# A change to a kernel

A Trainium2 kernel in raw Bass. Each change is traced through the code before it is run; then its result is given, and at the end why.

## The inputs

From the reference program:

~~~python
kernel_name = 'mk_seq_postln_d1_jaxref_r4_a0f94d'
_drawn_inputs = setup_inputs
def setup_inputs(seed: int=0):
    np.random.seed(seed)
    _w = jnp.asarray
    def _L0_attn_setup():
        import math
        import jax, jax.numpy as jnp
        import numpy as np
        D = 256
        NH = 16
        DH = D // NH
        def _rope(q, k, base=10000.0):
            half = q.shape[-1] // 2
            freqs = jnp.arange(half, dtype=q.dtype) / half
            theta = 1.0 / base ** freqs
            t = jnp.arange(q.shape[-2], dtype=q.dtype)
            ang = t[:, None] * theta[None, :]
            cos = jnp.cos(ang)[None, None, :, :]
            sin = jnp.sin(ang)[None, None, :, :]
            def rot(x):
                x1, x2 = (x[..., :half], x[..., half:])
                return jnp.concatenate([x1 * cos - x2 * sin, x1 * sin + x2 * cos], axis=-1)
            return (rot(q), rot(k))
        key = jax.random.key(seed)
        k1, k2, k3 = jax.random.split(key, 3)
        x = jax.random.normal(k1, (2, 512, D), dtype=jnp.float32)
        s = 1.0 / math.sqrt(D)
        W_qkv = jax.random.normal(k2, (D, 3 * D), dtype=jnp.float32) * s
        W_o = jax.random.normal(k3, (D, D), dtype=jnp.float32) * s
        return {'x': x, 'W_qkv': W_qkv, 'W_o': W_o}
    _L0_attn_in = _L0_attn_setup()
    def _L0_ffn_setup():
        import jax, jax.numpy as jnp
        import numpy as np
        IN_DIM = 256
        OUT_DIM = 256
        NUM_EXPERTS = 8
        TOP_K = 2
        key = jax.random.key(seed)
        ks = jax.random.split(key, 5)
        s = 1.0 / np.sqrt(IN_DIM)
        x = jax.random.normal(ks[0], (4, 512, IN_DIM), dtype=jnp.float32)
        Wg = jax.random.uniform(ks[1], (IN_DIM, NUM_EXPERTS), jnp.float32, -s, s)
        bg = jnp.zeros((NUM_EXPERTS,), jnp.float32)
        We = jax.random.uniform(ks[2], (NUM_EXPERTS, OUT_DIM, IN_DIM), jnp.float32, -s, s)
        be = jax.random.uniform(ks[3], (NUM_EXPERTS, OUT_DIM), jnp.float32, -s, s)
        return {'x': x, 'Wg': Wg, 'bg': bg, 'We': We, 'be': be}
    _L0_ffn_in = _L0_ffn_setup()
    _d = {'L0_attn_x': _L0_attn_in['x'], 'L0_attn_W_qkv': _L0_attn_in['W_qkv'], 'L0_attn_W_o': _L0_attn_in['W_o'], 'L0_ffn_Wg': _L0_ffn_in['Wg'], 'L0_ffn_bg': _L0_ffn_in['bg'], 'L0_ffn_We': _L0_ffn_in['We'], 'L0_ffn_be': _L0_ffn_in['be']}
    _x0 = _d['L0_attn_x']
    _d['L0_attn_x'] = jax.random.normal(jax.random.fold_in(jax.random.key(seed), 1), (16, 1024, 256), dtype=_x0.dtype)
    del _x0
    return _d
def setup_inputs(seed=0):
    import zlib
    import numpy as np
    out = dict(_drawn_inputs(seed))
    spreads = {'L0_ffn_bg': (0.0, 0.1)}
    factors = {}
    for name, (base, spread) in spreads.items():
        noise = np.random.default_rng([zlib.crc32(name.encode()), seed]).standard_normal(out[name].shape)
        drawn = base * np.exp(spread * noise) if base else spread * noise
        out[name] = jnp.asarray(drawn.astype(out[name].dtype))
    for name, factor in factors.items():
        out[name] = (out[name] * factor).astype(out[name].dtype)
    return out
~~~

## The kernel

This version passes the check below. Parts that the changes do not touch are left out, as marked.

~~~python
from contextlib import ExitStack
import numpy as np
import concourse.bass as bass
from concourse import mybir
F32 = mybir.dt.float32
F32R = mybir.dt.float32r
BF16 = mybir.dt.bfloat16
I32 = mybir.dt.int32
ALU = mybir.AluOpType
ACT = mybir.ActivationFunctionType
AX = mybir.AxisListType
P = 128
B, T, D = 16, 1024, 256
NH = 16
DH = D // NH
NE = 8
TILES = T // P
CH = 512
KT = D // P
QUAD = 4
SLOTS = NH // QUAD
ITEMS = 12
ITEM = [(kb, qc) for qc in range(T // CH) for kb in range(CH // P * (qc + 1))]
HALF = P // DH
TERMS = ((0, 0), (0, 1), (1, 0), (1, 1), (0, 2), (2, 0))
ROWS = len(TERMS) * DH
MROWS = ROWS + 3
VW = DH + 1
VQ = TILES * QUAD * VW + 32 - VW
EPS = 1e-5
FAR = -1e38
SENTINEL = 3e38
MAGIC = 0x5F3759DF
NB = 3
DMA = 16
BITEM = [(qt, kc) for kc in range(T // CH) for qt in range(CH // P * kc, TILES)]
LOADS = 2 * len(TERMS) * DMA
W_LOADS = 9
CONST_P, CONST_V = 5, 4
SWAP = [(i // DH) * DH + (i + DH // 2) % DH for i in range(32)]
# ... lines 41 to 46 stand in the diff
    ahead = seg in ("pre", "first", "mid")
    attend = seg in ("first", "mid", "last")
    behind = seg in ("mid", "last", "post")
    at = [[] for _ in range(SLOTS * ITEMS)]
# ... lines 51 to 93 stand in the diff
            if s + 1 < SLOTS:
                at[ITEMS * s + ITEMS + 1].append(("YT", s, 1))
# ... lines 96 to 151 stand in the diff
    for seg in ("mid", "pre"):
        steps = [s for s in plan(seg) if s[0] in BANKED]
        for n, step in enumerate(steps):
            out["pre" if seg == "pre" else "run", step] = n % NB
    return out
BANK = banks()
def bank(seg, step):
    return BANK["pre" if seg == "pre" else "run", step]
def ledger():
    book = {}
    def add(name, seg, step):
        book.setdefault((name, seg), []).append(step)
    for seg in SEGMENTS:
        for step in plan(seg):
# ... lines 166 to 171 left out
                add(f"stack{stack_of(seg, step)}", seg, step)
            if step[0] == "MT":
                add(f"maxrow{stack_of(seg, step)}", seg, step)
            if step[0] == "XL":
                add(f"x_loaded{step[1] % 2}", seg, step)
            for _ in range(LINKS.get(step[0], 0)):
# ... lines 178 to 183 stand in the diff
def stack_of(seg, step):
    kind, s = step[:2]
    if seg == "pre" or kind == "ST":
        return s
    return (s + {"LOAD": 3, "B": 2, "MT": 2}[kind]) % SLOTS
BOOK = ledger()
class Count:
    def __init__(self, seg, turn=None):
        self.seg, self.turn = seg, turn
    def from_start(self, name, offset, per=1):
        n = offset
        for seg in SEGMENTS[:SEGMENTS.index(self.seg)]:
            n += len(BOOK.get((name, seg), ())) * (NMID if seg == "mid" else 1)
        stride = len(BOOK.get((name, self.seg), ())) * per
        return self.turn * stride + n * per if self.seg == "mid" else n * per
    def at(self, name, step, per=1):
        here = BOOK[name, self.seg]
        return self.from_start(name, len(here) - here[::-1].index(step), per)
    def below(self, name, step, back=1, per=1):
        here = BOOK[name, self.seg]
        return self.from_start(name, here.index(step) + 1 - back, per)
    def so_far(self, name, step, per=1):
        n = 0
        for other in plan(self.seg):
            if other == step:
                break
            n += other in BOOK.get((name, self.seg), ())
        return self.from_start(name, n, per)
    def prev(self, name, step, per=1):
        before = SEGMENTS[:SEGMENTS.index(self.seg)]
# ... lines 214 to 224 left out
def attention_moe_kernel(nc, x, w_qkv, w_o, w_gate, b_gate, w_exp, b_exp, rot_cos, rot_sin, out):
# ... lines 226 to 228 left out
    with ExitStack() as ctx:
        def sb(name, shape, dt=F32):
            return ctx.enter_context(nc.sbuf_tensor(name, shape, dt))
# ... lines 232 to 237 left out
        wgate = sb("wgate_sb", [P, KT, NE])
        wgate_hi = sb("wgate_hi", [P, KT, P], F32R)
        wgate_lo = sb("wgate_lo", [P, KT, P], F32R)
        bgate = sb("bgate_sb", [P, 1])
        cos = sb("cos_sb", [P, T])
# ... lines 243 to 255 stand in the diff
        v_now = sb("v_now", [P, SLOTS, VQ])
        maxima = sb("maxima", [P, 2, QUAD * TILES])
        maxima_hi = sb("maxima_hi", [P, 2, QUAD * TILES // 2])
        maxrow = sb("maxrow", [QUAD * TILES, 3, P], BF16)
        maxrow_err = sb("maxrow_err", [QUAD * TILES, P])
        weights = sb("weights", [P, 2, QUAD, CH])
# ... lines 262 to 268 stand in the diff
        newton = sb("newton", [P, 8, 4])
        newton_i = sb("newton_i", [P, 2, 4], I32)
        zT_hi = sb("zT_hi", [P, KT, CH], F32R)
        zT_lo = sb("zT_lo", [P, KT, CH], F32R)
        narrow = sb("narrow", [P, CH + D])
# ... lines 274 to 280 left out
        gate_e = sb("gate_e", [P, 4, NE])
        picked = sb("picked", [P, 4, NE])
        chosen = sb("chosen", [P, 4, NE])
        gate_sum = sb("gate_sum", [P, 2, 4])
        gates = sb("gates", [P, 4, NE])
# ... lines 286 to 294 stand in the diff
        def v_heads(buf, s):
            return buf[:, s, 0:TILES * QUAD * VW].rearrange("p (b h v) -> p b h v", b=TILES, h=QUAD)
        def filled(eng, c, step):
            b = bank(c.seg, step)
            eng.wait_ge(full[b], c.at(f"bank{b}", step))
        def emptied(eng, c, step, prev=False):
# ... lines 301 to 318 left out
        def _(sp):
            for dst, src in ((wqkv[:, :, :], w_qkv.rearrange("(k p) n -> p k n", p=P)),
# ... lines 321 to 327 left out
                sp.dma_start(dst, src).then_inc(S["w_loaded"], DMA)
            def wait_all(*waits):
                for n, (name, value) in enumerate(waits):
                    sp.wait_ge(S[name], value)
                    if n + 1 < len(waits):
                        sp.sem_inc(S["sp_waits"], 1)
            def work(c, batch, kind, *a):
                step = (kind, *a)
                if kind == "XL":
                    (j,) = a
                    if j >= 2:
                        emptied(sp, c, ("XT", j - 2))
# ... lines 340 to 347 stand in the diff
                        waits += [(f"stack{n}", c.from_start(f"stack{n}", 0, LOADS)) for n in ((0, 1), (2,))[s]]
                        if s == 1:
# ... lines 350 to 365 stand in the diff
                        waits.append(("scores_ready", c.from_start("scores_ready", 0)))
                    wait_all(*waits)
                    for t, parts_qk in enumerate(TERMS):
                        for which, stack in enumerate((q_stack, k_stack)):
                            src = scratch[which, parts_qk[which], QUAD * n:QUAD * (n + 1)]
                            sp.dma_start(stack[DH * t:DH * (t + 1), n, :, :], src.rearrange("h d t -> d h t")) \
                              .then_inc(S[f"stack{n}"], DMA)
                elif kind == "MT":
                    n = stack_of(c.seg, step)
                    sp.wait_ge(S["maxrows_ready"], c.at("maxrows_ready", step))
                    for part in range(3):
                        dst = q_stack[ROWS + part:ROWS + part + 1, n, :, :]
                        sp.dma_start(dst.rearrange("o h (t q) -> o (h t) q", q=P), maxrow[:, part, :]) \
                          .then_inc(S[f"maxrow{n}"], DMA)
                elif kind == "XR":
                    (g,) = a
                    sp.dma_start(z[:, g], x_d[batch - 1, :, 4 * g:4 * g + 4, :]).then_inc(S[f"resid_loaded{g}"], DMA)
                elif kind == "N2A":
                    (g,) = a
                    sp.wait_ge(S["normed"], c.at("normed", step))
                    sp.dma_start(out_d[batch - 1, :, 4 * g:4 * g + 4, :], z[:, g]).then_inc(S["stored"], DMA)
                elif kind == "END" and ("stored", c.seg) in BOOK:
                    sp.wait_ge(S["stored"], c.at("stored", ("N2A", 1), DMA))
                    sp.sem_inc(S["sp_waits"], 1)
            run(sp, work)
# ... lines 391 to 404 stand in the diff
            pool.wait_ge(S["w_loaded"], W_LOADS * DMA)
            pool.wait_ge(S["const_p"], CONST_P)
            def work(c, batch, kind, *a):
                step = (kind, *a)
                if kind == "ROPE":
                    s, k = a
                    x1, ch = rope[:, k % 2], k // 2
                    pool.wait_ge(S["swapped"], c.at("swapped", step))
                    pool.tensor_tensor(x1, x1, cos[:, ch * CH:(ch + 1) * CH], ALU.mult)
                    pool.tensor_tensor(rope_swap[:, :], rope_swap[:, :], sin[:, ch * CH:(ch + 1) * CH], ALU.mult) \
# ... lines 415 to 420 stand in the diff
                        if s < SLOTS - 1:
                            emptied(pool, c, ("VP", TILES // 2 - 1))
                        if c.seg != "pre":
                            pool.wait_ge(S["attended"], c.at("attended", ("PV", ITEMS * s + ITEMS - 1)))
                    pool.sem_inc(S["pool_waits"], 1)
                    pool.tensor_copy(v_heads(v_now, s), v_heads(v_next, s)).then_inc(S["values_copied"], 1)
            run(pool, work)
        @block.scalar
        def _(act):
            def work(c, batch, kind, *a):
                step = (kind, *a)
                b = bk[bank(c.seg, step)] if kind in BANKED else None
                fr = free[bank(c.seg, step)] if kind in BANKED else None
                if kind == "XT":
                    (j,) = a
                    filled(act, c, step)
                    act.activation(xT[:, :, 2 * P * j:2 * P * (j + 1)], b[:, :].rearrange("p (k n) -> p k n", k=KT),
                                   ACT.Copy).then_inc(fr, 1)
                elif kind == "QK":
# ... lines 440 to 447 stand in the diff
                    if j == 0 and c.seg == "pre":
                        act.wait_ge(S["const_p"], CONST_P)
                    if j == 0 and c.seg != "pre":
                        act.wait_ge(S["values_copied"], c.at("values_copied", ("VCOPY", SLOTS - 1)))
                    for tt in range(2):
                        kb = 2 * j + tt
                        dst = v_next[:, :, kb * QUAD * VW:(kb + 1) * QUAD * VW]
# ... lines 455 to 457 left out
                    last.then_inc(fr, 1)
                elif kind == "ST":
# ... lines 460 to 462 left out
                    if c.seg == "first" and n == 0 and p == 0:
                        act.wait_ge(S["w_split"], 1)
                    act.wait_ge(S["scores_ready"], c.at("scores_ready", step))
                    if p == 0:
                        if n >= 2:
                            act.wait_ge(S["attended"], c.at("attended", ("PV", n - 2)))
                        elif c.seg != "first":
                            act.wait_ge(S["attended"], c.from_start("attended", n))
                    act.activation(weights[:, n % 2, 2 * p:2 * p + 2, c0:CH], st[p][:, :, c0:CH], ACT.Exp,
                                   scale=DH ** -0.5).then_inc(S["weights_ready"], 1)
                elif kind == "YE":
                    s, qc = a
                    act.wait_ge(S["attended"], c.at("attended", ("PV", ITEMS * s + (3, ITEMS - 1)[qc])))
# ... lines 476 to 486 left out
                    act.activation(head_out[:, :], pv[:, :], ACT.Copy).then_inc(S["head_out_ready"], 1)
                elif kind == "HT":
                    g, kt = a
                    filled(act, c, step)
                    if g:
                        emptied(act, c, ("WO", 0, 1))
# ... lines 493 to 499 stand in the diff
                    last.then_inc(S["normed"], 1)
                elif kind == "ZT":
                    g, kt = a
                    filled(act, c, step)
                    if g:
                        emptied(act, c, ("MOE", 0, 3, NE // 2 - 1))
                    act.activation(zT_hi[:, kt], b[:, :], ACT.Copy).then_inc(S["hi_ready"], 1)
                elif kind == "GL":
                    filled(act, c, step)
                    act.activation(logitsT[:, :], b[0:NE, :], ACT.Identity, bias=bgate[0:NE, :]).then_inc(fr, 1)
# ... lines 510 to 512 left out
                elif kind == "GT":
# ... lines 514 to 517 left out
                    act.activation(gatesT[:, :], b[0:NE, :], ACT.Copy).then_inc(fr, 1)
            act.wait_ge(S["w_loaded"], W_LOADS * DMA)
            run(act, work)
        @block.vector
        def _(dve):
            linked = [0]
            def link(c, step, ins):
                if linked[0] is None or linked[1:] != [c.seg, step]:
                    linked[:] = [0, c.seg, step]
                linked[0] += 1
                ins.then_inc(S["link"], 1)
                here = BOOK["link", c.seg]
                dve.wait_ge(S["link"], c.from_start("link", here.index(step) + linked[0]))
            def hold():
                dve.sem_inc(S["dve_waits"], 1)
            dve.memset(q_stack[:, :, :, :], 0.0).then_inc(S["zeroed_v"], 1)
            dve.memset(k_stack[:, :, :, :], 0.0).then_inc(S["zeroed_v"], 1)
            dve.memset(wgate_hi[:, :, :].bitcast(F32), 0.0).then_inc(S["zeroed_v"], 1)
            dve.memset(wgate_lo[:, :, :].bitcast(F32), 0.0).then_inc(S["zeroed_v"], 1)
# ... lines 537 to 543 stand in the diff
            for kt in range(KT):
                w = weights[:, kt].rearrange("p a n -> p (a n)")
                dve.tensor_copy(wexp_hi[:, kt], w).then_inc(S["hi_split"], 1)
                dve.tensor_copy(wgate_hi[:, kt, 0:NE], wgate[:, kt]).then_inc(S["hi_split"], 1)
            dve.wait_ge(S["hi_split"], 2 * KT)
            for kt in range(KT):
                w = weights[:, kt].rearrange("p a n -> p (a n)")
                dve.tensor_tensor(wexp_lo[:, kt], w, wexp_hi[:, kt].bitcast(F32), ALU.subtract)
                last = dve.tensor_tensor(wgate_lo[:, kt, 0:NE], wgate[:, kt], wgate_hi[:, kt, 0:NE].bitcast(F32),
                                         ALU.subtract)
# ... lines 554 to 572 stand in the diff
                fr = free[bank(c.seg, step)] if kind in BANKED else None
                if kind == "B":
                    s, it, hh = a
                    qt, kc = BITEM[it]
                    w = min(CH, P * (qt + 1) - CH * kc)
# ... lines 578 to 591 stand in the diff
                        dve.wait_ge(S[f"maxrow{n}"], c.so_far(f"maxrow{n}", step, 3 * DMA))
                    src = b[0:QUAD * TILES, 0:P]
                    link(c, step, dve.tensor_copy(maxrow[:, 0], src))
                    dve.tensor_tensor(maxrow_err[:, :], src, maxrow[:, 0], ALU.subtract).then_inc(fr, 1)
                    emptied(dve, c, step)
                    link(c, step, dve.tensor_copy(maxrow[:, 1], maxrow_err[:, :]))
                    dve.tensor_tensor(maxrow[:, 2], maxrow_err[:, :], maxrow[:, 1], ALU.subtract) \
                        .then_inc(S["maxrows_ready"], 1)
                elif kind == "ROPE":
                    s, k = a
                    emptied(dve, c, ("QK", s, k))
                    if c.seg != "pre" or (s, k) > (0, 0):
# ... lines 604 to 619 stand in the diff
                    src = b[:, :].rearrange("p (t j r) -> p t j r", t=4, j=QUAD)
                    inv = sum_inv[:, :].rearrange("p (t j) -> p t j", t=4)
                    link(c, step, dve.reciprocal(inv, src[:, :, :, DH]))
                    if s == 0 and qc == 0 and c.seg != "first":
                        emptied(dve, c, ("HT", 1, 1))
                    dst = heads[:, 4 * qc:4 * qc + 4, s * QUAD * DH:(s + 1) * QUAD * DH]
                    dve.tensor_tensor(dst.rearrange("p t (j d) -> p t j d", j=QUAD), src[:, :, :, 0:DH],
                                      inv.unsqueeze(3).to_broadcast([P, 4, QUAD, DH]), ALU.mult).then_inc(fr, 1)
                elif kind == "WO":
                    g, tp = a
                    filled(dve, c, step)
                    if tp == 0:
                        dve.wait_ge(S[f"resid_loaded{g}"], c.at(f"resid_loaded{g}", ("XR", g), DMA))
                    zz = z[:, g, 2 * tp:2 * tp + 2]
                    dve.tensor_tensor(zz, b[:, :].rearrange("p (t d) -> p t d", t=2), zz, ALU.add).then_inc(fr, 1)
                    emptied(dve, c, step)
                    dve.bn_stats(stats[:, 2 * tp], z[:, g, 2 * tp])
                    link(c, step, dve.bn_stats(stats[:, 2 * tp + 1], z[:, g, 2 * tp + 1]))
# ... lines 638 to 648 stand in the diff
                    dve.tensor_tensor(zT_lo[:, kt], b[:, :], zT_hi[:, kt].bitcast(F32), ALU.subtract).then_inc(fr, 1)
                elif kind == "GLT":
                    filled(dve, c, step)
                    dve.tensor_copy(logits[:, :, 0:NE], b[:, 0:4 * NE].rearrange("p (t e) -> p t e", t=4)).then_inc(fr, 1)
                elif kind == "GA":
# ... lines 654 to 659 left out
                    dve.tensor_tensor(shift[:, :, :], logits[:, :, 0:NE], top[:, :, 0:1].to_broadcast([P, 4, NE]),
                                      ALU.subtract).then_inc(S["shifted"], 1)
# ... lines 662 to 666 left out
                elif kind == "GB":
                    link(c, step, dve.tensor_tensor(picked[:, :, :], left[:, :, 0:NE], logits[:, :, 0:NE], ALU.not_equal))
                    dve.wait_ge(S["gate_exp"], c.at("gate_exp", ("GA", a[0])))
# ... lines 670 to 675 left out
                elif kind == "BE":
                    g, tp = a
                    filled(dve, c, step)
                    zz = z[:, g, 2 * tp:2 * tp + 2]
                    dve.tensor_tensor(zz, b[:, :].rearrange("p (t d) -> p t d", t=2), zz, ALU.add).then_inc(fr, 1)
                elif kind == "MOE":
                    g, t, ch = a
# ... lines 683 to 685 left out
                    if t == 0 and ch == 0:
                        dve.wait_ge(S["gates_ready"], c.at("gates_ready", ("GB", g)))
                    link(c, step, dve.scalar_tensor_tensor(
                        out=acc, in0=b[:, 0:D], scalar=gates[:, t, 2 * ch:2 * ch + 1], in1=acc, op0=ALU.mult, op1=ALU.add))
                    dve.scalar_tensor_tensor(
                        out=acc, in0=b[:, D:2 * D], scalar=gates[:, t, 2 * ch + 1:2 * ch + 2], in1=acc,
                        op0=ALU.mult, op1=ALU.add).then_inc(fr, 1)
# ... lines 693 to 707 stand in the diff
            pe.wait_ge(S["w_split"], 1)
            pe.wait_ge(S["const_v"], CONST_V)
            def split_matmul(dst, lhs, rhs):
                pairs = [(i, j, kt) for i, j in ((0, 0), (0, 1), (1, 0)) for kt in range(KT)]
                for i, j, kt in pairs:
# ... lines 713 to 715 left out
            def work(c, batch, kind, *a):
                step = (kind, *a)
                if kind in BANKED:
                    nb = bank(c.seg, step)
                    b, fu = bk[nb], full[nb]
                def room():
                    if c.seg != "pre" or BOOK[f"bank{nb}", "pre"].index(step) > 0:
                        pe.wait_ge(free[nb], c.below(f"bank{nb}", step, 1))
                if kind == "XT":
                    (j,) = a
                    pe.wait_ge(S[f"x_loaded{j % 2}"], c.at(f"x_loaded{j % 2}", ("XL", j), DMA))
# ... lines 727 to 732 left out
                elif kind == "QK":
                    s, k = a
                    which, ch = k % 2, k // 2
# ... lines 736 to 741 left out
                    last.then_inc(fu, 1)
                elif kind == "VP":
# ... lines 744 to 750 left out
                    last.then_inc(fu, 1)
                elif kind == "B":
                    s, it, hh = a
                    n = stack_of(c.seg, step)
                    qt, kc = BITEM[it]
                    w = min(CH, P * (qt + 1) - CH * kc)
# ... lines 757 to 771 stand in the diff
                    n, p = a
                    s, it = divmod(n, ITEMS)
                    kb, qc = ITEM[it]
                    c0 = score_width(kb, qc)
                    if it == 0 and p == 0:
                        pe.wait_ge(S[f"maxrow{s}"], c.so_far(f"maxrow{s}", step, 3 * DMA))
                    if c.seg != "first" or n > 0:
                        pe.wait_ge(S["weights_ready"], c.below("weights_ready", step, 2))
                    diagonal = kb * P >= qc * CH
                    for i in range(2):
                        hh = 2 * p + i
# ... lines 783 to 787 left out
                elif kind == "PV":
                    (n,) = a
                    s, it = divmod(n, ITEMS)
                    kb, qc = ITEM[it]
                    c0 = score_width(kb, qc)
                    if it == 0:
                        pe.wait_ge(S["values_copied"], c.so_far("values_copied", step))
# ... lines 795 to 814 left out
                elif kind == "HT":
                    g, kt = a
# ... lines 817 to 821 left out
                elif kind == "WO":
                    g, tp = a
# ... lines 824 to 831 left out
                elif kind == "ZT":
                    g, kt = a
# ... lines 834 to 860 left out
                elif kind == "BE":
                    g, tp = a
# ... lines 863 to 869 left out
                elif kind == "MOE":
                    g, t, ch = a
# ... lines 872 to 875 left out
def rotation_tables():
    half = DH // 2
# ... lines 878 to 901 left out
~~~

## The check

Each version is built for the chip and then run in the instruction-level simulator with its race detector on. The run must end, and the outputs must be finite and agree with the reference within bounds. A version can fail by a data race, a semaphore race, a deadlock, NaN or inf, wrong values, a read of memory that it has not written, or a refusal by the build. The simulator fills memory that was never written with NaN and refuses most reads of bytes that still belong to an earlier tile. The race detector takes semaphore waits and drains, with what follows from them, as order. Queue order serves between TensorE's matmuls and transposes, except in the row-tile case below; on another engine it does not order a compute instruction's write after an earlier compute instruction's read, whatever the distance. It also counts as data races, when nothing orders them, two engines on one PSUM bank and 32-partition quadrant, reads included; two matmuls from different row tiles of one tiling mode into one bank and quadrant; and two Pool instructions in which different Q7 cores both read or both write the same 16 partitions, the cores being counted from each operand's start partition. A wait on an engine's compute instruction covers its earlier compute instructions. Most reads of SBUF or PSUM bytes last written under another tensor's name are refused, padding included.

## Change 1, to the kernel above

~~~diff
--- before.py
+++ after.py
@@ -41,6 +41,9 @@
 LAST_B = ("B", SLOTS - 1, ITEMS - 1, QUAD - 1)
 def score_width(kb, qc):
     return max(0, kb * P - qc * CH)
+PE_WORK = {"XT": 2, "QK": 8, "VP": 8, "ST": 2, "PV": 4, "YT": 2, "HT": 2, "WO": 8, "ZT": 2, "GL": 6, "GLT": 1,
+           "GT": 2, "BE": 4, "MOE": 6, "MT": 1}
+RSTD_STEPS = 13
 SEGMENTS = ("pre", "first", "mid", "last", "post")
 NMID = B - 2
 def plan(seg):
@@ -51,43 +54,52 @@
     if ahead and seg != "pre":
         at[0] += [("XL", 0), ("XL", 1)]
         at[1] += [("XT", 0), ("XL", 2), ("XT", 1), ("XL", 3)]
-        at[2] += [("XT", 2), ("XT", 3)]
+        at[2] += [("XT", 2)]
+        at[3] += [("XT", 3)]
         for s in range(NH // HALF):
             for k in range(4):
-                n = 3 + 14 * s + 2 * k
+                n = (3, 27)[s] + 2 * k
                 at[n].append(("QK", s, k))
                 at[n + 1].append(("ROPE", s, k))
-                at[n + 3].append(("SPLIT", s, k))
+                at[n + 2].append(("CAST", s, k, 0))
+                at[n + 3].append(("CAST", s, k, 1))
         for j in range(TILES // 2):
-            at[12 + j].append(("VP", j))
+            at[15 + 3 * j].append(("VP", j))
         for s in range(SLOTS - 1):
-            at[(18, 26, 38)[s]].append(("VCOPY", s))
+            at[(25, 26, 38)[s]].append(("VCOPY", s))
     if attend:
         at[2].append(("VCOPY", SLOTS - 1))
     if behind:
         at[1].append(("YT", SLOTS - 1, 1))
-        for g, (moe0, moe1) in enumerate(((13, 27), (34, 44))):
-            o = 3 + 2 * g
-            at[0].append(("XR", g))
-            at[o - 1] += [("HT", g, kt) for kt in range(KT)]
-            at[o] += [("WO", g, tp) for tp in range(2)]
-            at[o + 1].append(("N1", g))
-            at[o + 2].append(("N1A", g))
-            o3 = (6, 28)[g]
-            at[o3] += [("ZT", g, kt) for kt in range(KT)]
-            at[o3 + 1].append(("GL", g))
-            at[o3 + 2].append(("GLT", g))
-            at[o3 + 3].append(("GA", g))
-            at[o3 + 4].append(("GB", g))
-            at[o3 + 5].append(("GT", g))
-            at[o3 + 5] += [("BE", g, tp) for tp in range(2)] if g else []
-            if not g:
-                at[o3 + 6] += [("BE", g, tp) for tp in range(2)]
+        for g in range(2):
+            at[2].append(("XR", g))
+            for kt in range(KT):
+                at[3 + 2 * g].append(("HT", g, kt))
+            for tp in range(2):
+                at[(4, 6)[g] + tp].append(("WO", g, tp))
+            first = (6, 9)[g]
+            for i in range(RSTD_STEPS):
+                at[first + i // 5].append(("RS", 1, g, i))
+            at[first + 3].append(("N1A", g))
+            gate = (10, 29)[g]
+            at[gate] += [("ZT", g, kt) for kt in range(KT)]
+            at[gate + 1] += [("GL", g)]
+            at[gate + 2] += [("GLT", g), ("GA", g)]
+            at[gate + 3] += [("GB", g), ("GT", g)]
+            at[gate + 4] += [("BE", g, tp) for tp in range(2)]
+            moe0, moe1 = ((14, 29), (33, 46))[g]
             jobs = [("MOE", g, t, c) for t in range(4) for c in range(NE // 2)]
             for n, job in enumerate(jobs):
                 at[moe0 + n * (moe1 - moe0) // len(jobs)].append(job)
-            at[moe1 + 1].append(("N2", g))
-            at[moe1 + 2].append(("N2A", g))
+            second = (29, 46)[g]
+            if g == 0:
+                at[second].append(("N2", g))
+                for i in range(RSTD_STEPS):
+                    at[second + 1 + i // 5].append(("RS", 2, g, i))
+                at[second + 4].append(("N2A", g))
+            else:
+                at[second] += [("N2", g), *(("RS", 2, g, i) for i in range(5))]
+                at[second + 1] += [*(("RS", 2, g, i) for i in range(5, RSTD_STEPS)), ("N2A", g)]
     if attend:
         for s in range(SLOTS):
             at[ITEMS * s + 6].append(("YT", s, 0))
@@ -96,56 +108,62 @@
     bslots = {"pre": (), "first": (0, 1, 2, 3), "mid": (0, 1, 2, 3), "last": (0, 1), "post": ()}[seg]
     for s in bslots:
         if s < SLOTS - 1:
+            at[ITEMS * s + ITEMS].append(("MC", s))
             at[ITEMS * s + ITEMS + 1].append(("MT", s))
     if seg == "mid" or seg == "last":
+        at[0].append(("MC", SLOTS - 1))
         at[1].append(("MT", SLOTS - 1))
     out = []
     if seg == "pre":
         out += [("XL", 0), ("XL", 1), ("XT", 0), ("XL", 2), ("XT", 1), ("XL", 3), ("XT", 2), ("XT", 3)]
+        jobs = []
         for s in range(NH // HALF):
+            jobs += [("VP", 2 * s + j) for j in range(2)]
             for k in range(4):
-                out += [("QK", s, k), ("ROPE", s, k), ("SPLIT", s, k)]
+                jobs += [("QK", s, k), ("ROPE", s, k), ("CAST", s, k, 0), ("CAST", s, k, 1)]
             if s == 0:
-                out += [("LOAD", 0), ("LOAD", 1)]
-        out += [("VP", j) for j in range(TILES // 2)] + [("VCOPY", s) for s in range(SLOTS - 1)]
+                jobs += [("LOAD", 0), ("LOAD", 1)]
+        out += jobs
+        out += [("VCOPY", s) for s in range(SLOTS - 1)]
         out += [("LOAD", 2)]
         for s in range(2):
             out += [("B", s, it, hh) for it in range(ITEMS) for hh in range(QUAD)]
-            out += [("MT", s)]
+            out += [("MC", s), ("MT", s)]
         return out
     for n in range(SLOTS * ITEMS):
         s, it = divmod(n, ITEMS)
+        row = []
         if attend:
             if it == 2 and (ahead or s == 0):
-                out.append(("LOAD", s))
-            out.append(("ST", n, 0))
-            bj = [("B", s, it, hh) for hh in range(QUAD)] if s in bslots else []
-            out += bj[:2]
-            out.append(("ST", n, 1))
-        ex = at[n]
-        half = (len(ex) + 1) // 2
-        out += ex[:half]
-        if attend:
-            out += bj[2:]
-        out += ex[half:]
+                row.append(("LOAD", s))
+            row += [("ST", n, 0), ("ST", n, 1)]
+        row += at[n]
         if attend and n:
-            out += [("PV", n - 1)]
+            row += [("PV", n - 1)]
             if (n - 1) % ITEMS in (3, ITEMS - 1):
-                out.append(("YE", (n - 1) // ITEMS, int((n - 1) % ITEMS != 3)))
+                row.append(("YE", (n - 1) // ITEMS, int((n - 1) % ITEMS != 3)))
         if n == 0 and behind:
-            out += [("PV", SLOTS * ITEMS - 1), ("YE", SLOTS - 1, 1)]
+            row += [("PV", SLOTS * ITEMS - 1), ("YE", SLOTS - 1, 1)]
+        marks = [PE_WORK.get(step[0], 0) for step in row]
+        total, done, nb = sum(marks), 0, 0
+        for step, mark in zip(row, marks):
+            out.append(step)
+            done += mark
+            while attend and s in bslots and nb < QUAD and done * QUAD >= (nb + 0.7) * total:
+                out.append(("B", s, it, nb))
+                nb += 1
     return out
 BANKED = ("XT", "QK", "VP", "YT", "HT", "WO", "ZT", "GL", "GLT", "GT", "BE", "MOE", "B", "MT")
 COUNTED = {
     "scores_ready": ("ST",), "weights_ready": ("ST",), "attended": ("PV",), "head_out_ready": ("YE",),
-    "swapped": ("ROPE",), "rotated": ("ROPE",), "parts_ready": ("SPLIT",), "parts_stored": ("SPLIT",),
-    "values_copied": ("VCOPY",), "maxima_ready": ("MT",), "maxrows_ready": ("MT",),
-    "stats_ready": ("N1", "N2"), "normed": ("N1A", "N2A"), "hi_ready": ("ZT",),
+    "swapped": ("ROPE",), "rotated": ("ROPE",), "cast": ("CAST",),
+    "values_copied": ("VCOPY",), "maxima_ready": ("MC",), "maxrows_ready": ("MT",),
+    "summed": ("N2",), "root": ("RS",), "normed": ("N1A", "N2A"), "hi_ready": ("ZT",),
     "shifted": ("GA",), "gate_exp": ("GA",), "gates_ready": ("GB",),
     "stored": ("N2A",),
 }
 LINKS = {
-    "SPLIT": 3, "YT": 1, "WO": 2, "N1": 12, "N2": 14, "MT": 2, "GA": 3, "GB": 4, "MOE": 1,
+    "YT": 1, "WO": 2, "N2": 1, "MT": 2, "GA": 3, "GB": 4, "MOE": 1,
 }
 def banks():
     out = {}
@@ -178,6 +196,11 @@
                 add("link", seg, step)
             if step[0] == "XR":
                 add(f"resid_loaded{step[1]}", seg, step)
+            if step[0] == "CAST" and not step[3]:
+                add("rest_ready", seg, step)
+            if step[0] == "CAST" and step[3]:
+                add("parts_ready", seg, step)
+                add(f"parts_stored{step[2] % 2}", seg, step)
             if step[0] == "ROPE":
                 add("turning", seg, step)
     return book
@@ -243,13 +266,13 @@
         sin = sb("sin_sb", [P, T])
         ident = sb("ident", [P, P])
         ident_bf = sb("ident_bf", [P, P], BF16)
-        far_qk = sb("far_qk", [P, P], BF16)
+        far_q = sb("far_q", [P, CH])
         far_kq = sb("far_kq", [P, P], BF16)
         x_in = sb("x_in", [P, 2, 2, D])
         xT = sb("xT", [P, KT, T])
         rope = sb("rope", [P, 2, CH])
         rope_swap = sb("rope_swap", [P, CH])
-        parts = sb("parts", [P, 3, CH], BF16)
+        parts = sb("parts", [P, 2, 3, CH], BF16)
         q_stack = sb("q_stack", [P, SLOTS, QUAD, T], BF16)
         k_stack = sb("k_stack", [P, SLOTS, QUAD, T], BF16)
         v_next = sb("v_next", [P, SLOTS, VQ])
@@ -262,7 +285,7 @@
         head_out = sb("head_out", [P, CH])
         sum_inv = sb("sum_inv", [P, 4 * QUAD])
         heads = sb("heads", [P, TILES, D])
-        headsT = sb("headsT", [P, KT, CH])
+        headsT = x_in.rearrange("p a t d -> p a (t d)")
         z = sb("z", [P, 2, 4, D])
         stats = sb("stats", [P, 4, 6])
         moments = sb("moments", [P, 2, 4, 2])
@@ -286,9 +309,9 @@
         st = [ctx.enter_context(nc.psum_tensor(f"scores{i}", [P, 2, CH], F32)) for i in range(2)]
         pv = ctx.enter_context(nc.psum_tensor("attend", [P, CH], F32))
         bk = [ctx.enter_context(nc.psum_tensor(f"bank{i}", [P, CH], F32)) for i in range(NB)]
-        names = [*COUNTED, "link", "turning", "sp_waits", "pool_waits", "dve_waits", "zeroed", "zeroed_v", "const_v", "const_p", "w_loaded", "hi_split", "w_split"]
+        names = [*COUNTED, "link", "rest_ready", "parts_ready", "turning", "sp_waits", "pool_waits", "dve_waits", "zeroed", "zeroed_v", "const_v", "const_p", "w_loaded", "hi_split", "w_split"]
         names += [f"{n}{i}" for n in ("stack", "maxrow") for i in range(SLOTS)]
-        names += [f"{n}{i}" for n in ("x_loaded", "resid_loaded") for i in range(2)]
+        names += [f"{n}{i}" for n in ("x_loaded", "resid_loaded", "parts_stored") for i in range(2)]
         S = {n: sem(n) for n in names}
         full = [sem(f"bank{i}_full") for i in range(NB)]
         free = [sem(f"bank{i}_free") for i in range(NB)]
@@ -340,8 +363,8 @@
                     nxt = batch if c.seg == "pre" else batch + 1
                     sp.dma_start(x_in[:, j % 2], x_d[nxt, :, 2 * j:2 * j + 2, :]) \
                       .then_inc(S[f"x_loaded{j % 2}"], DMA)
-                elif kind == "SPLIT":
-                    s, k = a
+                elif kind == "CAST" and a[2]:
+                    s, k, _ = a
                     which, ch = k % 2, k // 2
                     waits = [("parts_ready", c.at("parts_ready", step))]
                     if c.seg != "pre" and k == 0:
@@ -350,16 +373,16 @@
                             waits.append(("stack3", c.at("stack3", ("LOAD", 0), LOADS)))
                     wait_all(*waits)
                     dst = scratch[which].rearrange("a h d t -> (h d) a t")
-                    sp.dma_start(dst[s * P:(s + 1) * P, :, ch * CH:(ch + 1) * CH], parts[:, :, :]) \
-                      .then_inc(S["parts_stored"], DMA)
+                    sp.dma_start(dst[s * P:(s + 1) * P, :, ch * CH:(ch + 1) * CH], parts[:, k % 2]) \
+                      .then_inc(S[f"parts_stored{k % 2}"], DMA)
                 elif kind == "LOAD":
                     (s,) = a
                     n = stack_of(c.seg, step)
                     if c.seg != "pre" and s == 0:
-                        waits = [("parts_stored", c.from_start("parts_stored", 0, DMA))]
+                        waits = [(f"parts_stored{i}", c.from_start(f"parts_stored{i}", 0, DMA)) for i in range(2)]
                     else:
                         half = ((0, 0, 1) if c.seg == "pre" else (None, 0, 0, 1))[s]
-                        waits = [("parts_stored", c.at("parts_stored", ("SPLIT", half, 3), DMA))]
+                        waits = [(f"parts_stored{i}", c.at(f"parts_stored{i}", ("CAST", half, 2 + i, 1), DMA)) for i in range(2)]
                     if c.seg != "pre" and s > 0:
                         waits.append(("scores_ready", c.at("scores_ready", ("ST", ITEMS * s - 1, 1))))
                     elif c.seg in ("mid", "last"):
@@ -391,14 +414,14 @@
         @block.gpsimd
         def _(pool):
             pool.memset(ident[:, :], 0.0).then_inc(S["zeroed"], 1)
-            pool.memset(far_qk[:, :], 0.0).then_inc(S["zeroed"], 1)
+            pool.memset(far_q[:, :], 0.0).then_inc(S["zeroed"], 1)
             pool.memset(far_kq[:, :], 0.0).then_inc(S["zeroed"], 1)
             pool.memset(v_next[:, :, :], 1.0).then_inc(S["const_p"], 1)
             pool.memset(v_now[:, :, :], 1.0).then_inc(S["const_p"], 1)
             pool.wait_ge(S["zeroed"], 3)
             pool.affine_select(out=ident[:, :], in_=ident[:, :], compare_op=ALU.not_equal, fill=1.0, base=0,
                                pattern=[[-1, P]], channel_multiplier=1).then_inc(S["const_p"], 1)
-            pool.affine_select(out=far_qk[:, :], in_=far_qk[:, :], compare_op=ALU.is_ge, fill=FAR, base=0,
+            pool.affine_select(out=far_q[:, CH - P:], in_=far_q[:, CH - P:], compare_op=ALU.is_ge, fill=FAR, base=0,
                                pattern=[[-1, P]], channel_multiplier=1).then_inc(S["const_p"], 1)
             pool.affine_select(out=far_kq[:, :], in_=far_kq[:, :], compare_op=ALU.is_ge, fill=FAR, base=0,
                                pattern=[[1, P]], channel_multiplier=-1).then_inc(S["const_p"], 1)
@@ -415,6 +438,15 @@
                         .then_inc(S["turning"], 1)
                     pool.wait_ge(S["turning"], c.at("turning", step))
                     pool.tensor_tensor(x1, x1, rope_swap[:, :], ALU.add).then_inc(S["rotated"], 1)
+                elif kind == "CAST":
+                    s, k, n = a
+                    x1 = rope[:, k % 2]
+                    pool.wait_ge(S["cast"], c.at("cast", step))
+                    if n == 0:
+                        pool.tensor_tensor(x1, x1, parts[:, k % 2, 0], ALU.subtract).then_inc(S["rest_ready"], 1)
+                    else:
+                        pool.tensor_tensor(parts[:, k % 2, 2], x1, parts[:, k % 2, 1], ALU.subtract) \
+                            .then_inc(S["parts_ready"], 1)
                 elif kind == "VCOPY":
                     (s,) = a
                     if c.seg != "first" or s < SLOTS - 1:
@@ -440,8 +472,17 @@
                     s, k = a
                     filled(act, c, step)
                     if c.seg != "pre" or (s, k) > (0, 1):
-                        act.wait_ge(S["parts_ready"], c.below("parts_ready", ("SPLIT", s, k), 2))
+                        act.wait_ge(S["parts_ready"], c.below("parts_ready", ("CAST", s, k, 1), 2))
                     act.activation(rope[:, k % 2], b[:, :], ACT.Copy).then_inc(fr, 1)
+                elif kind == "CAST":
+                    s, k, n = a
+                    if n:
+                        act.wait_ge(S["rest_ready"], c.at("rest_ready", ("CAST", s, k, 0)))
+                    else:
+                        act.wait_ge(S["rotated"], c.at("rotated", ("ROPE", s, k)))
+                        if c.seg != "pre" or (s, k) > (0, 1):
+                            act.wait_ge(S[f"parts_stored{k % 2}"], c.below(f"parts_stored{k % 2}", ("CAST", s, k, 1), 1, DMA))
+                    act.activation(parts[:, k % 2, n], rope[:, k % 2], ACT.Copy).then_inc(S["cast"], 1)
                 elif kind == "VP":
                     (j,) = a
                     filled(act, c, step)
@@ -493,7 +534,7 @@
                     act.activation(headsT[:, kt], b[:, :], ACT.Copy).then_inc(fr, 1)
                 elif kind in ("N1A", "N2A"):
                     (g,) = a
-                    act.wait_ge(S["stats_ready"], c.at("stats_ready", (kind[:2], g)))
+                    act.wait_ge(S["root"], c.at("root", ("RS", int(kind[1]), g, RSTD_STEPS - 1)))
                     for t in range(4):
                         last = act.activation(z[:, g, t], z[:, g, t], ACT.Identity, bias=newton[:, 7, t:t + 1],
                                               scale=newton[:, 6, t:t + 1])
@@ -537,7 +578,7 @@
             dve.memset(logits[:, :, NE:], SENTINEL).then_inc(S["const_v"], 1)
             dve.memset(taken[:, :, :], SENTINEL).then_inc(S["const_v"], 1)
             dve.wait_ge(S["zeroed_v"], 4)
-            dve.memset(k_stack[ROWS:MROWS, :, :, :], 1.0).then_inc(S["const_v"], 1)
+            dve.memset(k_stack[ROWS:MROWS, :, :, :], -1.0).then_inc(S["const_v"], 1)
             dve.wait_ge(S["const_p"], CONST_P)
             dve.tensor_copy(ident_bf[:, :], ident[:, :]).then_inc(S["const_v"], 1)
             dve.wait_ge(S["w_loaded"], W_LOADS * DMA)
@@ -554,19 +595,24 @@
             last.then_inc(S["w_split"], 1)
             dve.wait_ge(S["w_split"], 1)
             dve.wait_ge(S["const_v"], CONST_V)
-            def rstd(c, step, g):
-                v, y, t, u = newton[:, 0], newton[:, 1], newton[:, 2], newton[:, 3]
-                link(c, step, dve.tensor_scalar(v, moments[:, g, :, 1], EPS, None, ALU.add))
-                link(c, step, dve.tensor_scalar(newton_i[:, 0], v.bitcast(I32), 1, None, ALU.logical_shift_right))
-                link(c, step, dve.tensor_scalar(y.bitcast(I32), newton_i[:, 0], -1.0, float(MAGIC), ALU.mult, ALU.add))
-                for n in range(3):
-                    link(c, step, dve.scalar_tensor_tensor(out=t, in0=y, scalar=-0.5, in1=y, op0=ALU.mult, op1=ALU.mult))
-                    link(c, step, dve.tensor_tensor(u, t, v, ALU.mult))
-                    dst = newton[:, 6] if n == 2 else newton[:, 4 + n]
-                    link(c, step, dve.scalar_tensor_tensor(out=dst, in0=u, scalar=1.5, in1=y, op0=ALU.add, op1=ALU.mult))
-                    y = dst
-                dve.scalar_tensor_tensor(out=newton[:, 7], in0=moments[:, g, :, 0], scalar=-1.0, in1=newton[:, 6],
-                                         op0=ALU.mult, op1=ALU.mult).then_inc(S["stats_ready"], 1)
+            def rstd_step(g, i):
+                v, t, u = newton[:, 0], newton[:, 2], newton[:, 3]
+                ys = [newton[:, 1], newton[:, 4], newton[:, 5], newton[:, 6]]
+                if i == 0:
+                    return dve.tensor_scalar(v, moments[:, g, :, 1], EPS, None, ALU.add)
+                if i == 1:
+                    return dve.tensor_scalar(newton_i[:, 0], v.bitcast(I32), 1, None, ALU.logical_shift_right)
+                if i == 2:
+                    return dve.tensor_scalar(ys[0].bitcast(I32), newton_i[:, 0], -1.0, float(MAGIC), ALU.mult, ALU.add)
+                if i == RSTD_STEPS - 1:
+                    return dve.scalar_tensor_tensor(out=newton[:, 7], in0=moments[:, g, :, 0], scalar=-1.0, in1=ys[3],
+                                                    op0=ALU.mult, op1=ALU.mult)
+                n, part = divmod(i - 3, 3)
+                if part == 0:
+                    return dve.scalar_tensor_tensor(out=t, in0=ys[n], scalar=-0.5, in1=ys[n], op0=ALU.mult, op1=ALU.mult)
+                if part == 1:
+                    return dve.tensor_tensor(u, t, v, ALU.mult)
+                return dve.scalar_tensor_tensor(out=ys[n + 1], in0=u, scalar=1.5, in1=ys[n], op0=ALU.add, op1=ALU.mult)
             def work(c, batch, kind, *a):
                 step = (kind, *a)
                 b = bk[bank(c.seg, step)] if kind in BANKED else None
@@ -578,14 +624,21 @@
                     filled(dve, c, step)
                     dst = (maxima[:, s % 2, hh * TILES + qt:hh * TILES + qt + 1] if kc == 0 else
                            maxima_hi[:, s % 2, hh * 4 + qt - 4:hh * 4 + qt - 3])
-                    dve.tensor_reduce(dst, b[:, 0:w], AX.X, ALU.max, negate=True).then_inc(fr, 1)
-                elif kind == "MT":
+                    if qt // 4 == kc:
+                        hold()
+                        dve.tensor_tensor_reduce(out=b[:, 0:w], in0=b[:, 0:w], in1=far_q[:, CH - w:CH], scale=1.0,
+                                                 scalar=-SENTINEL, op0=ALU.add, op1=ALU.max, accum_out=dst).then_inc(fr, 1)
+                    else:
+                        dve.tensor_reduce(dst, b[:, 0:w], AX.X, ALU.max).then_inc(fr, 1)
+                elif kind == "MC":
                     (s,) = a
                     last_b = ("B", s, ITEMS - 1, QUAD - 1)
                     emptied(dve, c, last_b, prev=s == SLOTS - 1 and c.seg != "pre")
                     m = maxima[:, s % 2].rearrange("p (h t) -> p h t", h=QUAD)[:, :, 4:TILES]
-                    dve.tensor_tensor(m, m, maxima_hi[:, s % 2].rearrange("p (h t) -> p h t", h=QUAD), ALU.min) \
+                    dve.tensor_tensor(m, m, maxima_hi[:, s % 2].rearrange("p (h t) -> p h t", h=QUAD), ALU.max) \
                         .then_inc(S["maxima_ready"], 1)
+                elif kind == "MT":
+                    (s,) = a
                     filled(dve, c, step)
                     n = (stack_of(c.seg, step) - 1) % SLOTS
                     if c.seg != "pre" or s > 0:
@@ -604,16 +657,6 @@
                         dve.wait_ge(S["rotated"], c.below("rotated", step, 1))
                     hold()
                     dve.stream_shuffle(rope_swap[:, :], rope[:, k % 2], SWAP).then_inc(S["swapped"], 1)
-                elif kind == "SPLIT":
-                    s, k = a
-                    x1 = rope[:, k % 2]
-                    dve.wait_ge(S["rotated"], c.at("rotated", ("ROPE", s, k)))
-                    if c.seg != "pre" or (s, k) > (0, 0):
-                        dve.wait_ge(S["parts_stored"], c.below("parts_stored", step, 1, DMA))
-                    link(c, step, dve.tensor_copy(parts[:, 0], x1))
-                    link(c, step, dve.tensor_tensor(x1, x1, parts[:, 0], ALU.subtract))
-                    link(c, step, dve.tensor_copy(parts[:, 1], x1))
-                    dve.tensor_tensor(parts[:, 2], x1, parts[:, 1], ALU.subtract).then_inc(S["parts_ready"], 1)
                 elif kind == "YT":
                     s, qc = a
                     filled(dve, c, step)
@@ -638,11 +681,15 @@
                     hold()
                     dve.bn_aggr(moments[:, g, 2 * tp], stats[:, 2 * tp])
                     link(c, step, dve.bn_aggr(moments[:, g, 2 * tp + 1], stats[:, 2 * tp + 1]))
-                elif kind == "N1":
-                    (g,) = a
-                    if g:
-                        dve.wait_ge(S["normed"], c.at("normed", ("N1A", 0)))
-                    rstd(c, step, g)
+                elif kind == "RS":
+                    which, g, i = a
+                    if i:
+                        dve.wait_ge(S["root"], c.below("root", step, 1))
+                    elif which == 2:
+                        dve.wait_ge(S["summed"], c.at("summed", ("N2", g)))
+                    if i == 0 and (which, g) != (1, 0):
+                        dve.wait_ge(S["normed"], c.so_far("normed", step))
+                    rstd_step(g, i).then_inc(S["root"], 1)
                 elif kind == "ZT":
                     g, kt = a
                     dve.wait_ge(S["hi_ready"], c.at("hi_ready", step))
@@ -693,15 +740,13 @@
                 elif kind == "N2":
                     (g,) = a
                     emptied(dve, c, ("MOE", g, 3, NE // 2 - 1))
-                    dve.wait_ge(S["normed"], c.below("normed", ("N2A", g), 1))
                     for t in range(3):
                         dve.bn_stats(stats[:, t], z[:, g, t])
                     link(c, step, dve.bn_stats(stats[:, 3], z[:, g, 3]))
                     hold()
                     for t in range(3):
                         dve.bn_aggr(moments[:, g, t], stats[:, t])
-                    link(c, step, dve.bn_aggr(moments[:, g, 3], stats[:, 3]))
-                    rstd(c, step, g)
+                    dve.bn_aggr(moments[:, g, 3], stats[:, 3]).then_inc(S["summed"], 1)
             run(dve, work)
         @block.tensor
         def _(pe):
@@ -757,15 +802,11 @@
                     if it == 0 and hh == 0:
                         pe.wait_ge(S[f"stack{n}"], c.so_far(f"stack{n}", step, LOADS))
                     room()
-                    diagonal = qt // 4 == kc
-                    last = pe.matmul(b[:, 0:w], q_stack[0:ROWS, n, hh, qt * P:(qt + 1) * P],
-                                     k_stack[0:ROWS, n, hh, kc * CH:kc * CH + w], start=True, stop=not diagonal)
-                    if diagonal:
-                        last = pe.matmul(b[:, w - P:w], ident_bf[:, :], far_qk[:, :], start=False, stop=True)
-                    last.then_inc(fu, 1)
+                    pe.matmul(b[:, 0:w], q_stack[0:ROWS, n, hh, qt * P:(qt + 1) * P],
+                              k_stack[0:ROWS, n, hh, kc * CH:kc * CH + w], start=True, stop=True).then_inc(fu, 1)
                 elif kind == "MT":
                     (s,) = a
-                    pe.wait_ge(S["maxima_ready"], c.at("maxima_ready", step))
+                    pe.wait_ge(S["maxima_ready"], c.at("maxima_ready", ("MC", s)))
                     room()
                     pe.transpose(b[0:QUAD * TILES, 0:P], maxima[:, s % 2, :], ident[:, :]).then_inc(fu, 1)
                 elif kind == "ST":
~~~

### Trace

1. Hunks in order.
 - PE_WORK, RSTD_STEPS: new constants.
 - plan: moves XT, QK, ROPE, VP, VCOPY, XR, HT, WO, the gate and MOE rows. SPLIT becomes CAST(s,k,0/1), N1 becomes RS steps, MC is cut from MT, and B is placed by PE work.
 - COUNTED, LINKS, ledger: adds cast, rest_ready, summed, root, parts_stored0/1.
 - Buffers: far_qk becomes far_q [P,512] F32, parts is doubled, headsT becomes a view of x_in.
 - SP: CAST store, LOAD waits.
 - Pool: far_q set-up, CAST subtractions.
 - ACT: QK wait, CAST copies, N1A/N2A wait on root.
 - DVE: k_stack rows become -1, rstd_step, B by `tensor_tensor_reduce`, MC, RS, N2 shortened; SPLIT and N1 go.
 - PE: B is one matmul; MT waits on MC.

2. B placement. `done * QUAD >= (nb + 0.7) * total`: every attend row has two ST, so total >= 4. At the row's end 4*total >= 3.7*total, so all four B of the row come out. B(0,11,3) is in row 11 and MC(0) in row 12. Every printed wait met below names a step earlier in the plan, or an earlier engine of the same step.

3. CAST data. ACT n=0 waits `rotated` at ROPE and writes parts[:,k%2,0]. Pool waits `cast`, subtracts into rope and raises rest_ready. ACT n=1 waits rest_ready and writes part 1. Pool waits `cast` again, writes part 2 and raises parts_ready, and SP stores. A chain of semaphores orders every access. These are the same three bf16 residuals as before, and Pool touches SBUF only.

4. CAST reuse. For QK(0,2), index 2, `below(..., 2)` gives 1, so CAST(0,0,1) has read rope[:,0]. In mid, CAST(0,0,1) is row 6 and QK(0,2) row 7. For index 0 the value reaches CAST(1,2,1) of the previous segment, the same parity. `parts_stored{k%2}` with back 1 waits for every earlier store of that half at 16 each, so two stores never share a semaphore in flight, the hazard the Trainium skill's DMA page warns of.

5. LOAD. `("CAST", half, 2 + i, 1)` is k=2 for parity 0 and k=3 for parity 1, the last of each. In mid CAST(0,3,1) is row 12 and LOAD(1) row 14; CAST(1,3,1) is row 36 and LOAD(3), which needs half 1, is row 38. Does a pre LOAD still follow DVE's zeroing of q_stack, now that DVE no longer splits? `stream_shuffle` on DVE raises swapped after those memsets, and swapped leads through rotated and cast to parts_stored. Closed.

6. headsT in x_in: [P,2,2,256] viewed as [P,2,512], both F32. HT(0) comes in row 3 after XT(3), which is appended first. ACT writes headsT after `filled`, and PE's HT transposes follow its XT reads in queue order, so x_in has been read. HT(1) in row 5 follows WO(0,1), and ACT does `emptied(act, c, ("WO", 0, 1))`. Next turn XL(0) and XL(1) have no wait of their own. SP has however waited at END for `stored`, after `normed` for N2A(1), which follows WO(1,1). Segment first uses no headsT. Closed.

7. VP(0) and VP(1) in pre now come directly after XT(3), before any QK. The VP body on PE is left out, so can VP(0) read xT too early? The pre banks are XT0..3 on 0,1,2,0, VP(0) on 1 and VP(1) on 2. If its body calls `room()`, as bank reuse needs, VP(0) waits for XT(1)'s release and VP(1) for XT(2)'s. ACT's later instruction covers its earlier ones, so xT columns 0-511 are written. VP(2) and VP(3) come after four QK. Mid has VP at rows 15, 18, 21, 24 and VCOPY(0) at 25, after VP(3); VCOPY(1) at 26 follows PV(23) of row 24.

8. far_q and B. Pool zeroes all 512 columns, zeroed reaches 3, and the select fills the last 128 with FAR where k > q. const_p still totals 5, and DVE waits for it. For qt=5, kc=1, w=256, `far_q[:, 256:512]` puts the triangle on the last block; qt=4 takes w=128. Operands: one PSUM input, one SBUF input, a 4-byte PSUM output, all starting at partition 0; this meets the one-PSUM-input rule of the Trainium skill's PSUM page. The release `fr` comes from this instruction, so PE's next matmul waits for the write to PSUM. The running maximum starts at -3e38, below every sum.

9. Sign. Maxima are now positive, merged with `ALU.max`, and k_stack rows 96-98 are -1, so ST still subtracts the maximum. const_v stays at 4, and LOAD writes only rows 0-95. The sentinel for the accumulator is finite.

10. MC/MT. MC(3) in mid row 0 uses maxima[:,1], while B(0) in rows 0-11 writes maxima[:,0]; MT(3) is row 1 and B(1) starts at row 12. PE waits maxima_ready at MC. B(2) reuses maxima[:,0] at row 24, after DVE's `filled` of MT(0) in row 13. maxima_hi goes with it.

11. RS. i=0..12: v, shift, guess, three Newton rounds at i=3..11, then the bias at 12; ys runs 1, 4, 5, 6 as before. Each i>0 waits for root of its predecessor. RS(1,1,0) in row 9 follows N1A(0), appended in the g=0 pass, and waits normed so_far. RS(2,0,0) waits summed and both N1A. RS(1,0,0) skips normed: could the previous turn's N2A(1) still read newton? WO(0,0) made DVE wait on resid_loaded0, whose DMA SP issued after waiting on that N2A. Closed.

12. moments, stats, z. The last WO `bn_aggr` is linked, and N2's last one raises summed, so N2 needs one link, as LINKS says. N2 dropping its normed wait is harmless, since it touches only z, stats and moments, and RS keeps that wait. MOE(0) ends in row 28 and N2(0) is row 29; MOE(1) ends in row 45 and N2(1) is row 46. XR at row 2 precedes WO at row 4 and follows END's `stored`.
 BE(0) and the first MOE share row 14, BE first. The wait between them would be in the left-out MOE lines; BE directly preceded MOE before as well, and its order is not changed here.

13. heads: HT(1,1) is row 5 and YT(0,0) is row 6, where DVE does `emptied(dve, c, ("HT", 1, 1))`. ZT(0) is row 10 after N1A(0) in row 9; ZT(1) in row 29 waits for the last MOE(0).

14. Space. far_q +1792, parts +3072, headsT -4096: +768 B per partition. The printed tensors plus likely sizes for wqkv, wo and the split experts come to about 206 KiB of the 208 KiB usable after the change. The total is not exact because some declarations are left out. The fold of headsT leaves growth small enough to be expected to fit.

15. Weighing. No fault was found. The riskiest new access is XL writing x_in over headsT, closed by END's wait on `stored` together with N2A's wait on `normed`. What remains is the build's view of `tensor_tensor_reduce`, the tight space, and the unseen VP and MOE lines. The forecast is that the version passes.

Verdict before the run: it passes the check (chance of passing: 82 in 100).

### Result

The version passed the check.

## Why change 1 passed

A near version failed with a semaphore race:

~~~text
SemaphoreRace: Activation (I-870) waits for semaphore $121 parts_stored >= 16, which can be met by SP (I-68) (incremented it to 16) and also by SP (I-70) (incremented it to 32): on hardware the wait may pass after either.
~~~

From that version to this one:

~~~diff
--- before.py
+++ after.py
@@ -201,5 +201,5 @@
             if step[0] == "CAST" and step[3]:
                 add("parts_ready", seg, step)
-                add("parts_stored", seg, step)
+                add(f"parts_stored{step[2] % 2}", seg, step)
             if step[0] == "ROPE":
                 add("turning", seg, step)
@@ -310,7 +310,7 @@
         pv = ctx.enter_context(nc.psum_tensor("attend", [P, CH], F32))
         bk = [ctx.enter_context(nc.psum_tensor(f"bank{i}", [P, CH], F32)) for i in range(NB)]
-        names = [*COUNTED, "link", "rest_ready", "parts_ready", "parts_stored", "turning", "sp_waits", "pool_waits", "dve_waits", "zeroed", "zeroed_v", "const_v", "const_p", "w_loaded", "hi_split", "w_split"]
+        names = [*COUNTED, "link", "rest_ready", "parts_ready", "turning", "sp_waits", "pool_waits", "dve_waits", "zeroed", "zeroed_v", "const_v", "const_p", "w_loaded", "hi_split", "w_split"]
         names += [f"{n}{i}" for n in ("stack", "maxrow") for i in range(SLOTS)]
-        names += [f"{n}{i}" for n in ("x_loaded", "resid_loaded") for i in range(2)]
+        names += [f"{n}{i}" for n in ("x_loaded", "resid_loaded", "parts_stored") for i in range(2)]
         S = {n: sem(n) for n in names}
         full = [sem(f"bank{i}_full") for i in range(NB)]
@@ -375,13 +375,13 @@
                     dst = scratch[which].rearrange("a h d t -> (h d) a t")
                     sp.dma_start(dst[s * P:(s + 1) * P, :, ch * CH:(ch + 1) * CH], parts[:, k % 2]) \
-                      .then_inc(S["parts_stored"], DMA)
+                      .then_inc(S[f"parts_stored{k % 2}"], DMA)
                 elif kind == "LOAD":
                     (s,) = a
                     n = stack_of(c.seg, step)
                     if c.seg != "pre" and s == 0:
-                        waits = [("parts_stored", c.from_start("parts_stored", 0, DMA))]
+                        waits = [(f"parts_stored{i}", c.from_start(f"parts_stored{i}", 0, DMA)) for i in range(2)]
                     else:
                         half = ((0, 0, 1) if c.seg == "pre" else (None, 0, 0, 1))[s]
-                        waits = [("parts_stored", c.at("parts_stored", ("CAST", half, 3, 1), DMA))]
+                        waits = [(f"parts_stored{i}", c.at(f"parts_stored{i}", ("CAST", half, 2 + i, 1), DMA)) for i in range(2)]
                     if c.seg != "pre" and s > 0:
                         waits.append(("scores_ready", c.at("scores_ready", ("ST", ITEMS * s - 1, 1))))
@@ -482,5 +482,5 @@
                         act.wait_ge(S["rotated"], c.at("rotated", ("ROPE", s, k)))
                         if c.seg != "pre" or (s, k) > (0, 1):
-                            act.wait_ge(S["parts_stored"], c.below("parts_stored", ("CAST", s, k, 1), 2, DMA))
+                            act.wait_ge(S[f"parts_stored{k % 2}"], c.below(f"parts_stored{k % 2}", ("CAST", s, k, 1), 1, DMA))
                     act.activation(parts[:, k % 2, n], rope[:, k % 2], ACT.Copy).then_inc(S["cast"], 1)
                 elif kind == "VP":
~~~

The easiest place to break was the reuse of `parts[:, k % 2]`: ACT's CAST writes a half that an SP store may still be reading. Two stores, one per half, can be in flight together, because SP issues each after `parts_ready` (and, for k=0 after `pre`, stack counts), not after the other half's store.

The near version counted both on one `parts_stored`. For CAST(0,2,0), `below(..., 2, DMA)` gives (2+1-2)·16 = 16. The message says I-68 and I-70 can both meet that 16; likely these are the stores of CAST(0,0,1) and CAST(0,1,1).

This version waits on `S[f"parts_stored{k % 2}"]` with back 1. For k=2 that is (1+1-1)·16 = 16 on `parts_stored0`. The next increment of that semaphore is the store of CAST(0,2,1), which needs `parts_ready`, which follows the very ACT copy that waited. So one store per semaphore is in flight. LOAD waits on both final counts, k=2 and k=3.

The deciding rule is the message's. The Trainium skill's DMA page agrees: a DMA's increments arrive from up to 16 engines, so two in flight on one semaphore can fill the count early, and each in-flight slot needs its own. On a chip the near version could overwrite a half still being stored (not run).

The trace in hindsight. The forecast was right. Step 4 decided it: "two stores never share a semaphore in flight" is exactly what the near version lacked.

Step 12 is false where it says "BE directly preceded MOE before as well": the old plan had BE(0) in row 12 and the first MOE(0) in row 13, with ST and B steps of row 13 between. They now share row 14, a closer spacing.

Steps 7 and 12 rested on left-out VP and MOE lines, step 6 on the left-out run loop, and step 14's 206 KiB was a guess. The pass settles the build's acceptance of `tensor_tensor_reduce` with a PSUM output, the space, and the VP and MOE order for the checker.

To carry over. When a staging buffer becomes two halves whose DMA stores can overlap, and a wait must show one half's store complete while the other's may still be in flight, check that each half has its own completion semaphore, and that the next store on it cannot issue before the wait has passed or the stores that the wait counts have completed.
